# A change to a kernel

A Trainium2 kernel in raw Bass. Each change is traced through the code before it is run; then its result is given, and at the end why.

## The inputs

The reference program's inputs, by name, type and shape:

~~~text
x: float32 [6250, 256]
src: int32 [200000]
dst: int32 [200000]
L0_gnn_W: float32 [512, 256]
L0_gnn_b: float32 [256]
L0_mix_Wqkv: float32 [256, 768]
L0_mix_Wout: float32 [256, 256]
L0_mix_gamma: float32 [256]
L0_ffn_router_w: float32 [8, 256]
L0_ffn_w1: float32 [8, 256, 256]
L0_ffn_b1: float32 [8, 256]
L0_ffn_w2: float32 [8, 256, 256]
L0_ffn_b2: float32 [8, 256]
~~~

## The kernel

This version passes the check below. Parts that the changes do not touch are left out, as marked.

~~~python
from collections import namedtuple
from contextlib import ExitStack
import concourse.bass as bass
from concourse import mybir
F32 = mybir.dt.float32
F16 = mybir.dt.float16
I32 = mybir.dt.int32
U32 = mybir.dt.uint32
ALU = mybir.AluOpType
ACT = mybir.ActivationFunctionType
AX = mybir.AxisListType
P = 128
NODES = 6250
EDGES = 200000
D = 256
KC = D // P
HEADS = 8
DH = D // HEADS
EXPERTS = 8
# ... lines 20 to 24 left out
BLOCKS = -(-NODES // P)
# ... lines 26 to 31 left out
SETS = 12
GROUP_TILES, GROUP_SPAN = 2, 11
SET_GROUPS = P // GROUP_SPAN
SET_TILES = SET_GROUPS * GROUP_TILES
SET_ROWS = SET_GROUPS * GROUP_SPAN
DENSE_TILES = SETS * SET_TILES
GROUPS_IN_ALL = SETS * SET_GROUPS
# ... lines 39 to 42 left out
BUILD_BUFS = 3
# ... lines 44 to 79 left out
HEAD_LINKS = 32
ROUTE_LINKS, PICK_LINKS = 9, 7
B1_TILES, B2_TILES = 4, 3
B1_DENSE, B2_DENSE = 2.1, 2.7
BUILD_COST, HI_COST, FINISH_COST = 0.46, 0.23, 0.6
# ... lines 85 to 90 stand in the diff
Finish = namedtuple("Finish", "set")
def zone_start(z):
    return TILE_NODES * (DENSE_TILES + z * ZONE_TILES) - ZONE_BACK
def set_start(s):
    return s * SET_NODES - SET_BACK
def sum_col(node):
    return node + ZONE_BACK
def zone_ends(tiles):
    return [j // ZONE_TILES for j in tiles if j % ZONE_TILES == ZONE_TILES - 1 or j == GATHER_TILES - 1]
# ... lines 100 to 111 left out
    for kind, tiles, budget in (("b1", B1_TILES, B1_DENSE), ("b2", B2_TILES, B2_DENSE)):
# ... lines 113 to 123 left out
UNITS, B_TILES = plan_b()
B1_UNITS, B2_UNITS = UNITS[:BLOCKS], UNITS[BLOCKS:]
HEAD0_PARTS = [range(B_TILES + sum(HEAD0_TILES[:n]), B_TILES + sum(HEAD0_TILES[:n + 1])) for n in range(3)]
# ... lines 127 to 133 left out
assert STEPS[-1][2].stop == GATHER_TILES
def dense_uses(pieces):
    return [("set", p.set) for p in pieces if isinstance(p, Finish)]
def use_order():
    order = ["base", "place", "flag"]
    for u in B1_UNITS:
        order += [("xn", u.block), *dense_uses(u.before), *dense_uses(u.after)]
        order += [("zone", z) for z in zone_ends(u.tiles)]
# ... lines 142 to 149 stand in the diff
        if e == 1 and m + 1 < BLOCKS:
            order.append(("q", m + 1))
        if e == 2:
            order.append(("combine", m))
        if e == 3:
            order.append(("bias", m))
        order += [("zone", z) for z in zone_ends(tiles)]
        if e == EXPERTS - 1 and m + 1 < BLOCKS:
            order.append(("tokens", m + 1))
    return order
USE = {name: n for n, name in enumerate(use_order())}
# ... lines 161 to 167 left out
def gps_kernel(nc, x, src, dst, gnn_w, gnn_b, wqkv, wout, gamma, router_wt, w1, b1t, w2, b2, consts, out):
    with ExitStack() as ctx:
        def sb(name, cols, dt=F32, rows=P):
            return ctx.enter_context(nc.sbuf_tensor("sb_" + name, [rows, cols], dt))
        def bank(name):
            return ctx.enter_context(nc.psum_tensor("ps_" + name, [P, 512], F32))
        def sem(name):
            return ctx.enter_context(nc.semaphore(name))
# ... lines 176 to 180 left out
        proj = bank("proj")
        hidden = [bank("hidden0"), bank("hidden1")]
        expert = [bank("expert0"), bank("expert1")]
# ... lines 184 to 186 left out
        context = [hidden[0][:, c * 2 * P:c * 2 * P + P + 1] for c in range(KC)]
# ... lines 188 to 200 left out
        w_mix = sb("w_mix", KC * D)
# ... lines 202 to 219 left out
        far_deg = sb("far_deg", BLOCKS)
# ... lines 221 to 231 left out
        stage = sb("stage", 14 * D)
# ... lines 233 to 240 left out
        sums3 = sums[:, :].rearrange("p (k c) -> p k c", k=KC)
        w_kv3 = w_kv[:, :].rearrange("p (k c) -> p k c", k=KC)
        w_aq3 = w_aq[:, :].rearrange("p (k c) -> p k c", k=KC)
        w_nb3 = w_nb[:, :].rearrange("p (k c) -> p k c", k=KC)
        w_out3 = w_out[:, :].rearrange("p (k c) -> p k c", k=KC)
# ... lines 246 to 255 left out
        def halves(ap):
            return ap.rearrange("p (k c) -> p k c", k=KC)
# ... lines 258 to 264 left out
        g_out, g_square, mixed, partly, x_mid = (buf(arena, n, late) for n in (9, 10, 11, 12, 13))
        tokens = buf(arena, 14, late)
# ... lines 267 to 269 left out
        x_b = [buf(stage, 3), buf(stage, 4)]
        kv_b = [stage[:, 5 * D:7 * D], stage[:, 7 * D:9 * D]]
        k_max = buf(stage, 9)
        k_max_row = buf(stage, 10)
        k_max_wide = buf(stage, 11)
        ctx_sb = buf(stage, 12)
        ctx_t = buf(stage, 13)
        k_b = [buf(stage, n) for n in range(KV_BUFS)]
        v_first = KV_BUFS * D
# ... lines 279 to 285 stand in the diff
        dist = key_onehot[:, :].bitcast(F32)[:, 0:TILES]
        row_number, row_float = set_sb[0:1, 0:GROUP_SPAN], set_sb[0:1, GROUP_SPAN:2 * GROUP_SPAN]
        PLACE_SLOT = RING - 6
        place_row = ring[0:1, PLACE_SLOT * (2 * D + 1):RING * (2 * D + 1)].bitcast(F32)[:, 0:SETS * SET_ROWS]
# ... lines 290 to 302 left out
        inv_deg = small[:, 109:110]
        st6 = small[:, 110:116]
        mv = small[:, 116:118]
        sq_var = small[:, 118:120]
# ... lines 307 to 346 left out
        half_built, half_evicted = sem("half_built"), sem("half_evicted")
# ... lines 348 to 351 left out
        turn_filled, turn_read = sem("turn_filled"), sem("turn_read")
# ... lines 353 to 363 left out
        k_landed = [sem(f"k_landed{n}") for n in range(KV_BUFS)]
        k_shifted, k_exped, context_summed = sem("k_shifted"), sem("k_exped"), sem("context_summed")
        mix_filled, mix_ready = sem("mix_filled"), sem("mix_ready")
        xnt_landed = [sem("xnt_landed0"), sem("xnt_landed1")]
# ... lines 368 to 374 stand in the diff
        hidden_filled = sem("hidden_filled")
        hidden_act = sem("hidden_act")
        expert_filled = sem("expert_filled")
        expert_added = sem("expert_added")
        out_stored = [sem("out_stored0"), sem("out_stored1")]
        block = ctx.enter_context(nc.Block())
# ... lines 381 to 388 left out
        def _(sp):
# ... lines 390 to 421 left out
            for b in range(BLOCKS):
# ... lines 423 to 425 left out
                sp.wait_ge(turn_read, USE["xn", b] + 1)
# ... lines 427 to 460 left out
            for b in range(BLOCKS):
                if b + 2 < BLOCKS:
                    sp.wait_ge(proj_filled, 2 * b + 1)
# ... lines 464 to 472 left out
        def _(pool):
# ... lines 474 to 489 left out
            pool.tensor_tensor(
# ... lines 491 to 493 left out
                ALU.add).then_inc(place_row_made, 1)
# ... lines 495 to 520 left out
        def _(pe):
# ... lines 522 to 524 left out
            def sum_tiles(tiles):
                for j in tiles:
                    z, place = divmod(j, ZONE_TILES)
                    first, last = place == 0, j in (z * ZONE_TILES + ZONE_TILES - 1, GATHER_TILES - 1)
                    oh, rows = onehot3[:, j % OH_RING, :], ring3[:, j % RING, :]
                    if first:
                        if z == MAIN_ZONE:
                            pe.wait_ge(set_copied, SETS)
                        wait(pe, zone_copied, z if z < MAIN_ZONE else z - 1)
                    pe.wait_ge(landed[j % RING], (j // RING + 1) * 16)
                    pe.wait_ge(onehot_made, j // OH_BATCH + 1)
                    pe.matmul(zone_bank(z)[:, 0:D], oh, rows[:, 0:D], start=first, stop=False, skip_group_check=True)
                    pe.matmul(zone_bank(z)[:, 0:D + 1], oh, rows[:, D:2 * D + 1], start=False, stop=last,
                              skip_group_check=True).then_inc(tiles_used, 1)
            def turn(use, ins):
                pe.wait_ge(turn_read, USE[use])
# ... lines 541 to 543 left out
            def turn_zones(tiles):
                for z in zone_ends(tiles):
                    pe.wait_ge(zone_copied, z + 1)
                    turn(("zone", z), zone_sb[z % 2]).then_inc(turn_filled, 1)
            def dense(pieces):
                for p in pieces:
                    if isinstance(p, Build):
                        build_group(p.set * SET_GROUPS + p.group)
                    elif isinstance(p, Mult):
                        multiply(p.set, p.chunk)
                    else:
                        place_set(p.set)
            def build_group(g):
                pe.wait_ge(dense_onehots, g * GROUP_TILES // DOH_BATCH + 1)
                for h in (0, 1):
                    q = g * 2 + h
                    wait(pe, half_evicted, q - BUILD_BUFS + 1)
                    keys = HALF_KEYS[h]
                    for n in range(GROUP_TILES):
                        place = (g * GROUP_TILES + n) % DOH_RING
                        mm = pe.matmul(build[q % BUILD_BUFS][:, 0:keys.stop - keys.start], lo_onehot3[:, place, :],
                                       key_onehot3[:, place, keys], start=n == 0, stop=n == GROUP_TILES - 1,
                                       skip_group_check=True)
                    mm.then_inc(half_built, 1)
            def multiply(s, chunk):
                first_half = chunk.stop <= HALF_HI[0].stop
                pe.wait_ge(half_evicted, (s + 1) * SET_GROUPS * 2 - first_half)
                wait(pe, set_copied, s)
                for h in chunk:
                    pe.matmul(set_sum[0:SET_ROWS, 0:D], adj3[:, h, :], rows16[:, h, 0:D], start=h == 0, stop=False,
                              skip_group_check=True)
                    mm = pe.matmul(set_sum[0:SET_ROWS, 0:D + 1], adj3[:, h, :], rows16[:, h, D:2 * D + 1],
                                   start=False, stop=h == BLOCKS - 1, skip_group_check=True)
                if chunk.stop == BLOCKS:
                    mm.then_inc(set_summed, 1)
            def place_set(s):
                pe.wait_ge(set_copied, s + 1)
                pe.wait_ge(placed, s + 1)
                pe.wait_ge(turn_read, USE["set", s])
# ... lines 583 to 586 left out
                pe.matmul(turned[:, D:D + 1], to, set_sb[0:SET_ROWS, D:D + 1], start=True, stop=True,
                          skip_group_check=True).then_inc(turn_filled, 1)
            pe.wait_ge(far_chain, 1)
            pe.matmul(turned[:, 0:GROUPS_IN_ALL], ones[0:1, :], rel_wide[0:1, 0:DENSE_TILES:GROUP_TILES],
                      start=True, stop=True, skip_group_check=True).then_inc(turn_filled, 1)
            pe.wait_ge(place_row_made, 3)
            pe.wait_ge(turn_read, USE["place"])
            for s in range(SETS):
                mm = pe.matmul(turned[0:SET_ROWS, 2 * P + s:2 * P + s + 1],
                               place_row[:, s * SET_ROWS:(s + 1) * SET_ROWS], ones[0:1, 0:1],
                               start=True, stop=True, skip_group_check=True)
            mm.then_inc(turn_filled, 1)
            pe.wait_ge(far_reduced, 1)
            pe.wait_ge(turn_read, USE["flag"])
# ... lines 601 to 603 left out
            with pe.If(some_far > 0):
                with pe.Fori(0, FAR_ZONES) as z:
                    pe.wait_ge(pre_landed, (z + 1) * (16 * ZONE_TILES))
                    stand_alone(pe, passed)
                    with pe.Fori(0, BLOCKS) as w:
                        n = z * BLOCKS + w
                        pe.wait_ge(pre_onehots, n + 1)
                        for j in range(ZONE_TILES):
                            oh, rows = onehot3[:, j, :], ring3[:, j, :]
                            pe.matmul(zone_sum[0][:, 0:D], oh, rows[:, 0:D], start=j == 0, stop=False,
                                      skip_group_check=True)
                            mm = pe.matmul(zone_sum[0][:, 0:D + 1], oh, rows[:, D:2 * D + 1], start=False,
                                           stop=j == ZONE_TILES - 1, skip_group_check=True)
                        mm.then_inc(pre_summed, 1)
# ... lines 618 to 624 left out
            def keys_values(b):
                pe.wait_ge(turn_read, USE["xn", b] + 1)
                wait(pe, kv_copied, b - 1)
                for c in range(KC):
                    mm = pe.matmul(kv_bank[b % 2][:, :], halves(xnt_b[b % 2])[:, c, :], w_kv3[:, c, :],
                                   start=c == 0, stop=c == KC - 1)
                mm.then_inc(kv_filled, 1)
            for u in B1_UNITS:
                pe.wait_ge(xn_copied, u.block + 1)
                turn(("xn", u.block), xn_b).then_inc(turn_filled, 1)
# ... lines 635 to 644 left out
            pe.matmul(hidden[0][:, :], zeros[:, 0:P], zeros[:, 0:1].to_broadcast([P, 512]), start=True, stop=False,
                      skip_group_check=True)
            def add_context(b):
                n, rows = b % KV_BUFS, rows_of(b)
                pe.wait_ge(k_exped, b + 1)
                for c in range(KC):
# ... lines 651 to 662 stand in the diff
                for c in range(KC):
                    mm = pe.matmul(proj[:, :], halves(xnt[b % 2])[:, c, :], w_aq3[:, c, :],
                                   start=c == 0, stop=c == KC - 1)
                mm.then_inc(proj_filled, 1)
            def turn_q(b):
                pe.wait_ge(q_ready, b + 1)
                sets, zones = windows_of(b)
                if sets:
                    pe.wait_ge(set_added, sets[-1] + 1)
                if zones:
                    pe.wait_ge(zone_added, zones[-1] + 1)
                turn(("q", b), q_soft)
                parts = [(set_start(s), set_deg[:, s:s + 1]) for s in sets]
                parts += [(zone_start(z), zone_deg[:, z:z + 1]) for z in zones]
                for n, (start, degrees) in enumerate(parts):
                    move = start - b * P
# ... lines 679 to 694 stand in the diff
            def route(b):
                pe.wait_ge(turn_read, USE["logits", b])
                for c in range(KC):
                    mm = pe.matmul(turned[:, 0:EXPERTS], halves(tokens_t[b % 2])[:, c, :], router3[:, c, :],
                                   start=c == 0, stop=c == KC - 1, skip_group_check=True)
                mm.then_inc(turn_filled, 1)
            def turn_combine(b):
                pe.wait_ge(turn_read, USE["combine", b])
                pe.wait_ge(combine_made, b + 1)
                pe.transpose(turned[0:EXPERTS, 0:P], combine[b % 2], eye).then_inc(turn_filled, 1)
            def add_b2(b):
                pe.wait_ge(turn_read, USE["bias", b])
                pe.matmul(turned[:, 0:D], combine_t, b2_row[:, :], start=True, stop=True,
                          skip_group_check=True).then_inc(turn_filled, 1)
            def up(b, e):
# ... lines 710 to 712 left out
                for j in range(KC):
                    for c in range(KC):
                        mm = pe.matmul(hidden[e % 2][:, j * P:(j + 1) * P],
                                       w1_sb[:, e, c, j * P:(j + 1) * P], halves(tokens_t[b % 2])[:, c, :],
                                       start=c == 0, stop=c == KC - 1, skip_group_check=True)
                mm.then_inc(hidden_filled, 1)
            def down(n):
                e = n % EXPERTS
                pe.wait_ge(hidden_act, n + 1)
                wait(pe, expert_added, n - 1)
                for c in range(KC):
# ... lines 724 to 749 stand in the diff
                if e == 0:
                    route(m)
                if e == 2:
                    if nxt:
# ... lines 754 to 771 left out
        def _(act):
            def clear_sums(n):
# ... lines 774 to 776 left out
                act.activation(cols, zeros[:, 0:1].to_broadcast([P, cols.shape[1]]),
                               ACT.Copy).then_inc(sums_cleared, 1)
            for g in range(GROUPS):
                act.wait_ge(rstd_made, g + 1)
                for n in PIECES_OF[g]:
# ... lines 782 to 785 left out
                    if n < HI_ON_VECTOR:
                        act.wait_ge(xn_made, n + 1)
                        act.activation(rows16[:, PIECES[n].start:PIECES[n].stop, 0:D],
                                       xn_all[:, PIECES[n].start:PIECES[n].stop, :], ACT.Copy).then_inc(hi_made, 1)
# ... lines 790 to 793 left out
            with act.If(some_far > 0):
                with act.Fori(0, FAR_ZONES * BLOCKS) as n:
                    act.wait_ge(pre_summed, n + 2)
                    act.wait_ge(pre_added, n + 1)
                    act.activation(zone_sb[0][:, :], zone_sum[0][:, 0:D + 1], ACT.Copy).then_inc(pre_copied, 1)
                act.wait_ge(pre_added, FAR_ZONES * BLOCKS + 1)
            def copy_zones(tiles):
                for z in zone_ends(tiles):
                    act.wait_ge(tiles_used, min((z + 1) * ZONE_TILES, GATHER_TILES) + RING)
                    wait(act, zone_added, z - 1)
                    act.activation(zone_sb[z % 2][:, :], zone_bank(z)[:, 0:D + 1], ACT.Copy).then_inc(zone_copied, 1)
            def dense(pieces):
                for p in pieces:
                    if isinstance(p, Build):
                        for h in (0, 1):
                            q = (p.set * SET_GROUPS + p.group) * 2 + h
                            act.wait_ge(half_built, q + 1)
                            to = adj3[:, HALF_HI[h].start:HALF_HI[h].stop,
                                      p.group * GROUP_SPAN:(p.group + 1) * GROUP_SPAN]
                            keys = HALF_KEYS[h].stop - HALF_KEYS[h].start
                            act.activation(to, build[q % BUILD_BUFS][:, 0:keys].rearrange(
                                "p (h c) -> p h c", c=GROUP_SPAN), ACT.Copy).then_inc(half_evicted, 1)
                    elif isinstance(p, Mult) and p.chunk.stop == BLOCKS:
                        act.wait_ge(set_summed, p.set + 1)
                        if p.set:
                            act.wait_ge(turn_filled, USE["set", p.set - 1] + 1)
                        act.activation(set_sb[0:SET_ROWS, :], set_sum[0:SET_ROWS, 0:D + 1],
                                       ACT.Copy).then_inc(set_copied, 1)
# ... lines 822 to 826 left out
            for u in B1_UNITS:
                b = u.block
                act.wait_ge(turn_filled, USE["xn", b] + 1)
                wait(act, xnt_stored[b % 2], b // 2 * 16)
                act.activation(xnt_b[b % 2], turned[:, 0:D], ACT.Copy).then_inc(turn_read, 1)
                if b + 1 < BLOCKS:
                    make_xn(b + 1)
                dense(u.before)
# ... lines 835 to 837 left out
                act.activation(kv_b[b % 2], kv_bank[b % 2][:, :], ACT.Copy).then_inc(kv_copied, 1)
                copy_zones(u.tiles)
                dense(u.after)
            def exp_keys(b):
# ... lines 842 to 854 stand in the diff
            def copy_q(b):
                act.wait_ge(turn_filled, USE["q", b] + 1)
                act.activation(q_turned, turned[:, 0:D + 1], ACT.Copy).then_inc(turn_read, 1)
            def copy_tokens(b):
                act.wait_ge(turn_filled, USE["tokens", b] + 1)
                act.activation(tokens_t[b % 2], turned[:, 0:D], ACT.Copy).then_inc(turn_read, 1)
            def gelu(b, e):
                act.wait_ge(hidden_filled, b * EXPERTS + e + 1)
                act.wait_ge(expert_filled, b * EXPERTS + e + 1)
                for j in range(KC):
# ... lines 865 to 875 stand in the diff
                nxt, after = m + 1 < BLOCKS, m + 2 < BLOCKS
                copy_zones(tiles)
                if e == 2:
                    act.wait_ge(turn_filled, USE["combine", m] + 1)
                    act.activation(combine_t, turned[0:EXPERTS, 0:P], ACT.Copy).then_inc(turn_read, 1)
# ... lines 881 to 892 left out
        def _(dve):
            dve.sem_inc(pre_added, 1)
            class Chain:
                def __init__(self, done, before, links=0):
                    self.done, self.before, self.links = done, before, links
                def link(self, ins, meanwhile=None):
                    self.links += 1
                    ins.then_inc(self.done, 1)
                    if meanwhile:
                        next(meanwhile, None)
                    dve.wait_ge(self.done, self.before + self.links)
# ... lines 904 to 955 left out
            def measure_groups():
                by_group = (P, GROUPS_IN_ALL, GROUP_TILES)
                dve.wait_ge(turn_filled, USE["base"] + 1)
                dve.scalar_tensor_tensor(
# ... lines 960 to 962 left out
                    op0=ALU.add, op1=ALU.subtract).then_inc(turn_read, 1)
                dve.wait_ge(turn_read, USE["base"] + 1)
                dve.scalar_tensor_tensor(out=group_out, in0=group_rel, scalar=-1.0, in1=group_rel, op0=ALU.mult,
                                         op1=ALU.max).then_inc(dist_made, 1)
            def join_distances():
                dve.wait_ge(turn_filled, USE["place"] + 1)
                dve.tensor_scalar(place_col[0:SET_ROWS, :], turned[0:SET_ROWS, 2 * P:2 * P + SETS], REACH, None,
                                  ALU.add).then_inc(turn_read, 1)
                yield
                dve.wait_ge(dist_made, 3)
                dve.scalar_tensor_tensor(out=dist[:, 0:DENSE_TILES], in0=group_out, scalar=REACH - GROUP_REACH,
                                         in1=dist[:, 0:DENSE_TILES], op0=ALU.add, op1=ALU.max).then_inc(dist_made, 1)
# ... lines 975 to 981 left out
                dve.tensor_scalar(group_out, dist[:, 0:DENSE_TILES], REACH, -20000.0, ALU.is_gt,
                                  ALU.mult).then_inc(edge_chain, 1)
# ... lines 984 to 1028 left out
            with dve.If(some_far > 0):
# ... lines 1030 to 1035 left out
                with dve.Fori(0, FAR_ZONES) as z:
                    dve.tensor_scalar(far_now[:, :], far[:, bass.ds(z * ZONE_TILES, ZONE_TILES)], -1.0, None,
                                      ALU.add).then_inc(pre_chain, 1)
                    with dve.Fori(0, BLOCKS) as w:
# ... lines 1040 to 1051 left out
                        dve.tensor_tensor(far_deg[:, bass.ds(w, 1)], zone_sb[0][:, D:D + 1],
                                          far_deg[:, bass.ds(w, 1)], ALU.add).then_inc(pre_added, 1)
                        dve.wait_ge(pre_added, n + 2)
                    dve.wait_ge(pre_chain, z * (BLOCKS + 1) + BLOCKS + 1)
            dve.tensor_scalar(rel_pairs, rel_wide.unsqueeze(2).to_broadcast([P, TILES, 2]), REACH, None,
                              ALU.add).then_inc(rel_made, 1)
            dve.wait_ge(turn_filled, USE["place"] + 1)
# ... lines 1059 to 1076 left out
            def onehots(tiles):
                for j in tiles:
                    if j % OH_BATCH == 0:
                        make_onehots(j + LEAD)
                        yield
# ... lines 1082 to 1086 left out
            dve.tensor_tensor(group_rel, group_out, group_rel, ALU.add).then_inc(edge_chain, 1)
            dve.wait_ge(edge_chain, 2)
            dve.tensor_copy(lo_pairs3, src_lo.bitcast(I32).unsqueeze(2).to_broadcast([P, DENSE_TILES, 2]))
            dve.scalar_tensor_tensor(out=src_hi, in0=src_hi.bitcast(I32), scalar=float(GROUP_SPAN), in1=group_rel,
                                     op0=ALU.mult, op1=ALU.add).then_inc(edge_chain, 1)
            dve.wait_ge(edge_chain, 3)
            dve.tensor_scalar(rel_pairs[:, 0:DENSE_TILES, :], src_hi.unsqueeze(2).to_broadcast([P, DENSE_TILES, 2]),
                              GROUP_REACH, None, ALU.add).then_inc(edge_chain, 1)
# ... lines 1095 to 1108 left out
            def dense(pieces):
                for p in pieces:
                    if isinstance(p, Build):
                        t = (p.set * SET_GROUPS + p.group + 1) * GROUP_TILES
                        if t % DOH_BATCH == 0:
                            make_dense_onehots(t // DOH_BATCH - 1 + dense_lead)
                    elif isinstance(p, Mult):
                        if p.chunk.start == 0:
                            if p.set >= 2:
                                dve.wait_ge(turn_filled, USE["set", p.set - 2] + 1)
                            dve.tensor_scalar(place_onehot[p.set % 2][0:SET_ROWS, :], iota_w[0:SET_ROWS],
                                              place_col[0:SET_ROWS, p.set:p.set + 1], None,
                                              ALU.is_equal).then_inc(placed, 1)
                    else:
                        add_set(p.set)
            def add_set(s):
                dve.wait_ge(turn_filled, USE["set", s] + 1)
# ... lines 1126 to 1129 left out
                dve.tensor_tensor(window, turned3, window, ALU.add).then_inc(set_added, 1)
                dve.wait_ge(set_added, s + 1)
                stand_alone(dve, turn_read)
            def add_zones(tiles):
                for z in zone_ends(tiles):
                    dve.wait_ge(turn_filled, USE["zone", z] + 1)
                    wait(dve, zone_added, z)
                    first = sum_col(zone_start(z))
                    window = sums3[:, :, first:first + P]
                    dve.tensor_tensor(window, turned3, window, ALU.add).then_inc(turn_read, 1)
                    dve.tensor_copy(zone_deg[:, z:z + 1], zone_sb[z % 2][:, D:D + 1]).then_inc(zone_added, 1)
                    dve.wait_ge(turn_read, USE["zone", z] + 1)
# ... lines 1142 to 1157 left out
            dve.wait_ge(turn_filled, USE["k_col"] + 1)
            dve.tensor_reduce(k_col, turned3, AX.X, ALU.max).then_inc(turn_read, 1)
            dve.wait_ge(turn_read, USE["k_col"] + 1)
# ... lines 1161 to 1165 left out
            for c in range(KC):
                chain.link(dve.tensor_scalar(halves(k_max_wide)[:, c, :], ones[:, :], k_col[:, c:c + 1], None,
                                             ALU.mult))
            dve.wait_ge(turn_filled, USE["k_row"] + 1)
            dve.tensor_copy(k_max_row, turned[:, 0:D]).then_inc(turn_read, 1)
            dve.wait_ge(turn_read, USE["k_row"] + 1)
            def shift_keys(b):
                n, rows = b % KV_BUFS, rows_of(b)
                dve.wait_ge(k_landed[n], b // KV_BUFS * 32 + 32)
                dve.tensor_tensor(k_b[n][0:rows], k_b[n][0:rows], k_max_row[0:rows],
# ... lines 1176 to 1190 stand in the diff
                dve.tensor_tensor(self_part, proj[:, 0:D], bias_row[:, :], ALU.add)
                chain.link(dve.tensor_reduce(q_max, by_head(proj[:, D:2 * D]), AX.X, ALU.max))
                dve.tensor_tensor(by_head(q_soft), by_head(proj[:, D:2 * D]),
                                  q_max.unsqueeze(2).to_broadcast([P, HEADS, DH]),
                                  ALU.subtract).then_inc(proj_read, 1)
                assert chain.links == SPLIT_LINKS
            def soften_q(b):
                chain = Chain(q_chain, b * Q_LINKS, SPLIT_LINKS)
                dve.wait_ge(q_exped, b + 1)
                chain.link(dve.tensor_reduce(q_sum, by_head(q_soft), AX.X, ALU.add))
                chain.link(dve.reciprocal(q_sum, q_sum))
                dve.tensor_tensor(by_head(q_soft), by_head(q_soft),
                                  q_sum.unsqueeze(2).to_broadcast([P, HEADS, DH]), ALU.mult).then_inc(q_ready, 1)
            def invert_degrees(b, meanwhile=None):
                chain = Chain(head_chain, b * HEAD_LINKS)
                dve.wait_ge(turn_read, USE["q", b] + 1)
                chain.link(dve.tensor_tensor(inv_deg, q_turned[:, D:D + 1], far_deg[:, b:b + 1], ALU.add), meanwhile)
                chain.link(dve.tensor_scalar(inv_deg, inv_deg, 1.0, None, ALU.max), meanwhile)
                chain.link(dve.reciprocal(inv_deg, inv_deg), meanwhile)
                return chain
            def take_parts(b, chain, meanwhile=None):
# ... lines 1212 to 1217 stand in the diff
                dve.scalar_tensor_tensor(out=mixed, in0=proj[:, D:2 * D], scalar=mv[:, 0:1], in1=gamma_row[:, :],
                                         op0=ALU.subtract, op1=ALU.mult).then_inc(proj_read, 1)
            def find_norms(b, chain, meanwhile=None):
# ... lines 1221 to 1226 stand in the diff
                chain.link(dve.tensor_scalar(inv_norms[:, 0:1], inv_norms[:, 0:1], RSQRT_UNSCALE, 1.0 / NORM_FLOOR,
                                             ALU.mult, ALU.min), meanwhile)
            def join_parts(b, chain, meanwhile=None):
                dve.wait_ge(xin_landed[b % 2], b // 2 * 16 + 16)
                chain.link(dve.scalar_tensor_tensor(out=partly, in0=g_out, scalar=inv_norms[:, 0:1],
                                                    in1=x_in[b % 2], op0=ALU.mult, op1=ALU.add), meanwhile)
                chain.link(dve.scalar_tensor_tensor(out=x_mid, in0=mixed, scalar=inv_norms[:, 1:2], in1=partly,
                                                    op0=ALU.mult, op1=ALU.add), meanwhile)
                chain.link(dve.bn_stats(st6b, x_mid), meanwhile)
                stand_alone(dve, passed)
                chain.link(dve.bn_aggr(mvb, st6b), meanwhile)
                chain.link(dve.tensor_scalar(var_b, mvb[:, 1:2], LN_EPS, None, ALU.add), meanwhile)
            def make_tokens(b, chain, meanwhile=None):
                rsqrt_scaled(chain, var_b, inv_b, h_b, small_i[:, 26:27], meanwhile)
                chain.link(dve.tensor_scalar(inv_b, inv_b, RSQRT_UNSCALE, None, ALU.mult), meanwhile)
                dve.tensor_scalar(tokens, x_mid, mvb[:, 0:1], inv_b, ALU.subtract, ALU.mult).then_inc(tokens_ready, 1)
            def start_output(b, chain):
# ... lines 1244 to 1250 stand in the diff
                dve.tensor_copy(logits, turned[:, 0:EXPERTS]).then_inc(turn_read, 1)
                dve.wait_ge(turn_read, USE["logits", b] + 1)
                stand_alone(dve, passed)
                chain.link(dve.max(top8, logits), meanwhile)
# ... lines 1255 to 1257 left out
                chain.link(dve.scalar_tensor_tensor(out=rest, in0=pick1, scalar=-3.0e38, in1=logits,
                                                    op0=ALU.mult, op1=ALU.add), meanwhile)
# ... lines 1260 to 1265 left out
            def weigh(b):
# ... lines 1267 to 1271 left out
                dve.scalar_tensor_tensor(out=combine[b % 2], in0=pick2, scalar=route2, in1=comb_part,
                                         op0=ALU.mult, op1=ALU.add).then_inc(combine_made, 1)
                assert chain.links == ROUTE_LINKS
                dve.wait_ge(combine_made, b + 1)
            def add_expert(n):
# ... lines 1277 to 1279 left out
                dve.scalar_tensor_tensor(out=out_sb[b % 2], in0=expert[e % 2][:, 0:D],
                                         scalar=combine[b % 2][:, e:e + 1], in1=out_sb[b % 2],
                                         op0=ALU.mult, op1=ALU.add).then_inc(expert_added, 1)
            def add_bias(b):
                dve.wait_ge(turn_filled, USE["bias", b] + 1)
# ... lines 1285 to 1297 stand in the diff
            chain.link(ins, meanwhile)
            chain.link(dve.tensor_scalar(ctx_scale, ctx_scale, SCALE, None, ALU.mult), meanwhile)
            for c in range(KC):
                ins = dve.scalar_tensor_tensor(out=halves(ctx_sb)[:, c, :], in0=context[c][:, 0:P],
                                               scalar=ctx_scale[:, c:c + 1], in1=head_mask,
                                               op0=ALU.mult, op1=ALU.mult)
            chain.link(ins, meanwhile)
            dve.wait_ge(turn_filled, USE["context"] + 1)
            dve.tensor_copy(ctx_t, turned[:, 0:D]).then_inc(turn_read, 1)
# ... lines 1307 to 1325 stand in the diff
                nxt, after = m + 1 < BLOCKS, m + 2 < BLOCKS
                meanwhile = onehots(tiles)
                if e == 0:
                    pick(m, meanwhile)
# ... lines 1330 to 1397 left out
~~~

## The check

Each version is built for the chip and then run in the instruction-level simulator with its race detector on. The run must end, and the outputs must be finite and agree with the reference within bounds. A version can fail by a data race, a semaphore race, a deadlock, NaN or inf, wrong values, a read of memory that it has not written, or a refusal by the build. The simulator fills memory that was never written with NaN and refuses most reads of bytes that still belong to an earlier tile.

## Change 1, to the kernel above

~~~diff
--- before.py
+++ after.py
@@ -85,6 +85,7 @@
 HEAD0_TILES = (4, 4, 8)
 MAIN_RATE = 2.6
 EARLY_EXPERTS = 6
+PROJECT0, SOFTEN0, TURN_Q0, COPY_Q0, NEIGHBOURS0 = BLOCKS - 6, BLOCKS - 5, BLOCKS - 4, BLOCKS - 3, BLOCKS - 2
 Unit = namedtuple("Unit", "kind block tiles before after")
 Build = namedtuple("Build", "set group")
 Mult = namedtuple("Mult", "set chunk")
@@ -142,8 +143,10 @@
     order += ["k_col", "k_row"]
     for u in B2_UNITS:
         order += [*dense_uses(u.before), *dense_uses(u.after)] + [("zone", z) for z in zone_ends(u.tiles)]
-    order += [("zone", z) for z in zone_ends(HEAD0_PARTS[0])] + [("q", 0), "context"]
-    order += [("zone", z) for part in HEAD0_PARTS[1:] for z in zone_ends(part)] + [("tokens", 0)]
+        if u.block == TURN_Q0:
+            order.append(("q", 0))
+    order.append("context")
+    order += [("zone", z) for part in HEAD0_PARTS for z in zone_ends(part)] + [("tokens", 0)]
     for m, e, tiles in STEPS:
         if e == 0:
             order.append(("logits", m))
@@ -279,7 +282,7 @@
         v_b = [stage[:, v_first + n * (D + KC):v_first + (n + 1) * (D + KC)].rearrange("p (k c) -> p k c", k=KC)
                for n in range(KV_BUFS)]
         act_h = [buf(stage, n) for n in range(4)]
-        q_turned = stage[:, 4 * D:5 * D + 1]
+        q_turned = stage[:, 10 * D - (D + 2):10 * D - 1]
         combine_t = stage[0:EXPERTS, 6 * D:6 * D + P]
         rel_wide = stage[:, 14 * D - TILES:14 * D]
         key_number = stage[:, 5 * D:5 * D + KEY_COLS]
@@ -368,7 +371,8 @@
         xin_landed = [sem("xin_landed0"), sem("xin_landed1")]
         proj_filled, proj_read = sem("proj_filled"), sem("proj_read")
         q_chain, q_exped, q_ready = sem("q_chain"), sem("q_exped"), sem("q_ready")
-        head_chain = sem("head_chain")
+        head_chain, head0_chain = sem("head_chain"), sem("head0_chain")
+        neighbours0_filled, neighbours0_read = sem("neighbours0_filled"), sem("neighbours0_read")
         tokens_ready = sem("tokens_ready")
         route_chain, gap_made, tanh_made, combine_made = (
             sem("route_chain"), sem("gap_made"), sem("tanh_made"), sem("combine_made"))
@@ -651,12 +655,6 @@
                     mm = pe.matmul(context[c], k_b[n][0:rows, c * P:(c + 1) * P], v_b[n][0:rows, c, :],
                                    start=False, stop=b == BLOCKS - 1, skip_group_check=True)
                 mm.then_inc(context_summed, 1)
-            for u in B2_UNITS:
-                dense(u.before)
-                sum_tiles(u.tiles)
-                add_context(u.block)
-                dense(u.after)
-                turn_zones(u.tiles)
             def project(b):
                 pe.wait_ge(xnt_landed[b % 2], b // 2 * 16 + 16)
                 wait(pe, proj_read, 2 * b)
@@ -679,16 +677,35 @@
                     mm = pe.matmul(turned[:, D:D + 1], shifted16[:, P - move:2 * P - move], degrees,
                                    start=n == 0, stop=n == len(parts) - 1, skip_group_check=True)
                 mm.then_inc(turn_filled, 1)
+            def neighbours(b):
+                for c in range(KC):
+                    mm = pe.matmul(proj[:, 0:D], sums3[:, c, sum_col(b * P):sum_col(b * P) + P], w_nb3[:, c, :],
+                                   start=c == 0, stop=c == KC - 1, skip_group_check=True)
+                return mm
             def mix(b):
                 pe.wait_ge(turn_read, USE["q", b] + 1)
                 pe.wait_ge(proj_read, 2 * b + 1)
-                for c in range(KC):
-                    pe.matmul(proj[:, 0:D], sums3[:, c, sum_col(b * P):sum_col(b * P) + P], w_nb3[:, c, :],
-                              start=c == 0, stop=c == KC - 1, skip_group_check=True)
+                if b:
+                    neighbours(b)
+                else:
+                    pe.wait_ge(neighbours0_read, 1)
                 for c in range(KC):
                     mm = pe.matmul(proj[:, D:2 * D], halves(q_turned[:, 0:D])[:, c, :], w_mix3[:, c, :],
                                    start=c == 0, stop=c == KC - 1, skip_group_check=True)
                 mm.then_inc(proj_filled, 1)
+            for u in B2_UNITS:
+                dense(u.before)
+                sum_tiles(u.tiles)
+                add_context(u.block)
+                dense(u.after)
+                turn_zones(u.tiles)
+                if u.block == PROJECT0:
+                    project(0)
+                if u.block == TURN_Q0:
+                    turn_q(0)
+                if u.block == NEIGHBOURS0:
+                    pe.wait_ge(proj_read, 1)
+                    neighbours(0).then_inc(neighbours0_filled, 1)
             def turn_tokens(b):
                 pe.wait_ge(tokens_ready, b + 1)
                 turn(("tokens", b), tokens).then_inc(turn_filled, 1)
@@ -724,26 +741,24 @@
                     mm = pe.matmul(expert[e % 2][:, 0:D], halves(act_h[e % len(act_h)])[:, c, :], w2_sb[:, e, c, :],
                                    start=c == 0, stop=c == KC - 1, skip_group_check=True)
                 mm.then_inc(expert_filled, 1)
-            project(0)
-            sum_tiles(HEAD0_PARTS[0])
-            turn_zones(HEAD0_PARTS[0])
-            turn_q(0)
             pe.wait_ge(k_chain, 6)
             turn("context", ctx_sb).then_inc(turn_filled, 1)
-            sum_tiles(HEAD0_PARTS[1])
+            sum_tiles(HEAD0_PARTS[0])
             pe.wait_ge(turn_read, USE["context"] + 1)
-            pe.wait_ge(proj_read, 1)
+            pe.wait_ge(half_evicted, GROUPS_IN_ALL * 2)
             for c in range(KC):
-                mm = pe.matmul(proj[:, c * D:(c + 1) * D], halves(ctx_t)[:, c, :], w_out3[:, c, :],
+                mm = pe.matmul(hidden[1][:, c * D:(c + 1) * D], halves(ctx_t)[:, c, :], w_out3[:, c, :],
                                start=True, stop=True, skip_group_check=True)
             mm.then_inc(mix_filled, 1)
+            turn_zones(HEAD0_PARTS[0])
+            sum_tiles(HEAD0_PARTS[1])
             turn_zones(HEAD0_PARTS[1])
-            pe.wait_ge(mix_ready, 1)
+            pe.wait_ge(mix_ready, 2)
             mix(0)
             sum_tiles(HEAD0_PARTS[2])
             turn_zones(HEAD0_PARTS[2])
+            project(1)
             turn_tokens(0)
-            project(1)
             for m, e, tiles in STEPS:
                 nxt, after = m + 1 < BLOCKS, m + 2 < BLOCKS
                 sum_tiles(tiles)
@@ -842,13 +857,6 @@
                 n, rows = b % KV_BUFS, rows_of(b)
                 act.wait_ge(k_shifted, b + 1)
                 act.activation(k_b[n][0:rows], k_b[n][0:rows], ACT.Exp).then_inc(k_exped, 1)
-            exp_keys(0)
-            for u in B2_UNITS:
-                if u.block + 1 < BLOCKS:
-                    exp_keys(u.block + 1)
-                dense(u.before)
-                copy_zones(u.tiles)
-                dense(u.after)
             def exp_q(b):
                 act.wait_ge(proj_read, 2 * b + 1)
                 act.activation(q_soft, q_soft, ACT.Exp).then_inc(q_exped, 1)
@@ -865,11 +873,21 @@
                     ins = act.activation(halves(act_h[e % len(act_h)])[:, j, :], hidden[e % 2][:, j * P:(j + 1) * P],
                                          ACT.Gelu, bias=b1_col[:, e * KC + j:e * KC + j + 1])
                 ins.then_inc(hidden_act, 1)
-            exp_q(0)
-            copy_zones(HEAD0_PARTS[0])
-            copy_q(0)
-            copy_zones(HEAD0_PARTS[1])
-            copy_zones(HEAD0_PARTS[2])
+            exp_keys(0)
+            for u in B2_UNITS:
+                if u.block + 1 < BLOCKS:
+                    exp_keys(u.block + 1)
+                dense(u.before)
+                copy_zones(u.tiles)
+                dense(u.after)
+                if u.block == PROJECT0:
+                    exp_q(0)
+                if u.block == COPY_Q0:
+                    copy_q(0)
+            act.wait_ge(mix_filled, 1)
+            act.activation(w_mix[:, D:2 * D], hidden[1][:, D:2 * D], ACT.Copy).then_inc(mix_ready, 1)
+            for part in HEAD0_PARTS:
+                copy_zones(part)
             copy_tokens(0)
             exp_q(1)
             for m, e, tiles in STEPS:
@@ -1176,15 +1194,6 @@
                                   ALU.subtract).then_inc(k_shifted, 1)
             shift_keys(0)
             shift_keys(1)
-            for u in B2_UNITS:
-                for _ in onehots(u.tiles):
-                    pass
-                if u.block + 2 < BLOCKS:
-                    shift_keys(u.block + 2)
-                dense(u.before)
-                dense(u.after)
-                add_zones(u.tiles)
-            k_links = chain
             def split_projection(b):
                 chain = Chain(q_chain, b * Q_LINKS)
                 dve.wait_ge(proj_filled, 2 * b + 1)
@@ -1212,6 +1221,9 @@
                 dve.wait_ge(proj_filled, 2 * b + 2)
                 dve.scalar_tensor_tensor(out=g_out, in0=proj[:, 0:D], scalar=inv_deg, in1=self_part,
                                          op0=ALU.mult, op1=ALU.add)
+                take_mixed(b, chain, meanwhile)
+            def take_mixed(b, chain, meanwhile=None):
+                dve.wait_ge(proj_filled, 2 * b + 2)
                 chain.link(dve.bn_stats(st6, proj[:, D:2 * D]), meanwhile)
                 stand_alone(dve, passed)
                 chain.link(dve.bn_aggr(mv, st6), meanwhile)
@@ -1221,6 +1233,8 @@
                 chain.link(dve.tensor_scalar(g_out, g_out, 0.0, None, ALU.max), meanwhile)
                 chain.link(dve.tensor_tensor_reduce(g_square, g_out, g_out, 1.0, 0.0, ALU.mult, ALU.add,
                                                     sq_var[:, 0:1]), meanwhile)
+                scale_norms(b, chain, meanwhile)
+            def scale_norms(b, chain, meanwhile=None):
                 chain.link(dve.tensor_scalar(sq_var[:, 1:2], mv[:, 1:2], LN_EPS, None, ALU.add), meanwhile)
                 rsqrt_scaled(chain, sq_var, inv_norms, h2, small_i[:, 24:26], meanwhile)
                 dve.tensor_scalar(inv_norms[:, 1:2], inv_norms[:, 1:2], RSQRT_UNSCALE, None, ALU.mult)
@@ -1244,7 +1258,7 @@
                 dve.wait_ge(tokens_ready, b + 1)
                 wait(dve, out_stored[b % 2], b // 2 * 16)
                 chain.link(dve.tensor_tensor(out_sb[b % 2], x_mid, tokens, ALU.add))
-                assert chain.links == HEAD_LINKS
+                assert chain.links == HEAD_LINKS or not b
             def pick(b, meanwhile):
                 chain = Chain(route_chain, b * ROUTE_LINKS)
                 dve.wait_ge(turn_filled, USE["logits", b] + 1)
@@ -1285,13 +1299,36 @@
                 dve.wait_ge(expert_added, b * EXPERTS + 1)
                 dve.tensor_tensor(out_sb[b % 2], turned[:, 0:D], out_sb[b % 2], ALU.add).then_inc(turn_read, 1)
                 dve.wait_ge(turn_read, USE["bias", b] + 1)
-            split_projection(0)
-            for _ in onehots(HEAD0_PARTS[0]):
-                pass
-            add_zones(HEAD0_PARTS[0])
-            soften_q(0)
+            head0 = Chain(head0_chain, 0)
+            def take_neighbours():
+                dve.wait_ge(turn_read, USE["q", 0] + 1)
+                head0.link(dve.tensor_tensor(inv_deg, q_turned[:, D:D + 1], far_deg[:, 0:1], ALU.add))
+                head0.link(dve.tensor_scalar(inv_deg, inv_deg, 1.0, None, ALU.max))
+                head0.link(dve.reciprocal(inv_deg, inv_deg))
+                dve.wait_ge(neighbours0_filled, 1)
+                dve.scalar_tensor_tensor(out=g_out, in0=proj[:, 0:D], scalar=inv_deg, in1=self_part,
+                                         op0=ALU.mult, op1=ALU.add).then_inc(neighbours0_read, 1)
+                dve.wait_ge(neighbours0_read, 1)
+                head0.link(dve.tensor_scalar(g_out, g_out, 0.0, None, ALU.max))
+                head0.link(dve.tensor_tensor_reduce(g_square, g_out, g_out, 1.0, 0.0, ALU.mult, ALU.add,
+                                                    sq_var[:, 0:1]))
+            for u in B2_UNITS:
+                for _ in onehots(u.tiles):
+                    pass
+                if u.block + 2 < BLOCKS:
+                    shift_keys(u.block + 2)
+                dense(u.before)
+                dense(u.after)
+                add_zones(u.tiles)
+                if u.block == PROJECT0:
+                    split_projection(0)
+                if u.block == SOFTEN0:
+                    soften_q(0)
+                if u.block == NEIGHBOURS0:
+                    take_neighbours()
+            k_links = chain
             chain = k_links
-            meanwhile = onehots(HEAD0_PARTS[1])
+            meanwhile = onehots(HEAD0_PARTS[0])
             dve.wait_ge(context_summed, BLOCKS)
             for c in range(KC):
                 ins = dve.reciprocal(ctx_scale[:, c:c + 1], context[c][:, P:P + 1])
@@ -1307,19 +1344,21 @@
             for _ in meanwhile:
                 pass
             dve.wait_ge(mix_filled, 1)
-            dve.tensor_copy(w_mix[:, :], proj[:, :]).then_inc(mix_ready, 1)
+            dve.tensor_copy(w_mix[:, 0:D], hidden[1][:, 0:D]).then_inc(mix_ready, 1)
+            add_zones(HEAD0_PARTS[0])
+            for _ in onehots(HEAD0_PARTS[1]):
+                pass
             add_zones(HEAD0_PARTS[1])
-            dve.wait_ge(mix_ready, 1)
+            dve.wait_ge(mix_ready, 2)
             meanwhile = onehots(HEAD0_PARTS[2])
-            chain = invert_degrees(0, meanwhile)
-            take_parts(0, chain, meanwhile)
-            find_norms(0, chain, meanwhile)
-            join_parts(0, chain, meanwhile)
+            take_mixed(0, head0, meanwhile)
+            scale_norms(0, head0, meanwhile)
+            join_parts(0, head0, meanwhile)
             for _ in meanwhile:
                 pass
             add_zones(HEAD0_PARTS[2])
-            make_tokens(0, chain)
-            start_output(0, chain)
+            make_tokens(0, head0)
+            start_output(0, head0)
             split_projection(1)
             heads = {}
             for m, e, tiles in STEPS:
~~~

### Trace

1. Hunks in order.
   - Constants: BLOCKS = 49, so PROJECT0..NEIGHBOURS0 are units 43, 44, 45, 46, 47.
   - `use_order`: "q",0 moves into B2 unit 45; "context" precedes all three HEAD0 zone lists.
   - `q_turned`: stage columns 1024..1280 become 2302..2558.
   - Semaphores: new `head0_chain`, `neighbours0_filled`, `neighbours0_read`.
   - PE: B2 loop moved below `mix` and gains project(0), turn_q(0), neighbours(0); `neighbours` split from `mix`; the w_out product goes to bank `hidden[1]`; `mix_ready` wait 1 becomes 2; project(1) precedes turn_tokens(0).
   - ACT: B2 loop moved, gains exp_q(0), copy_q(0) and a copy of half of `hidden[1]` into `w_mix`.
   - DVE: B2 loop moved; `take_parts` and `find_norms` split; the `HEAD_LINKS` assert gains `or not b`; block 0's head runs on `head0 = Chain(head0_chain, 0)`.

2. Order of `turned`. PE in unit 45 runs dense, sum_tiles, add_context, dense, turn_zones, project (not this unit), turn_q(0). `use_order` lists dense uses, zones, then "q". Afterwards PE turns "context", then the zones of parts 0, 1, 2, then tokens; the list matches. Zones stay before "q" inside unit 45, so the indices agree.

3. Does the delayed copy_q in ACT unit 46 block anything? A zone turned in unit 46 waits for the "q" read. copy_zones for zone z needs its own tiles summed by PE and zone z-2 added. Dense pieces in unit 46 could matter, but the costs are about 132·0.46 + 12·49·0.23 + 12·0.6 = 203, against 49·2.1 = 103 in B1 and 2.7 a unit in B2, so dense work would run out near unit 37. The body of `plan_b` is left out. No cycle appears here.

4. Early block 0. PE unit 43: project(0) gives `proj_filled` 1. DVE unit 43: split_projection(0) gives `proj_read` 1. ACT unit 43: exp_q(0) gives `q_exped` 1. DVE unit 44: soften_q(0) gives `q_ready` 1. PE unit 45: turn_q(0). Each wait points to an earlier unit or to another engine's same unit in one direction. Whether SP has issued the load behind `xnt_landed[0]` by then stands in lines 427 to 460, which are left out.

5. `q_turned` at 2302..2558. It overlaps columns of `k_max` (2304..2559) but not `k_max_row` (from 2560). `k_max` feeds the "k_col" step before B2, and copy_q writes in unit 46, far behind it. `KV_BUFS` is left out; `k_max_row` at 10·D allows at most 4, which ends the v buffers at 8·256 + 8 = 2056. Clear of the new range.

6. `proj` with neighbours(0). PE waits `proj_read` 1, writes columns 0..255 and signals `neighbours0_filled`. DVE reads them into `g_out` and increments `neighbours0_read`. mix(0) writes columns 256..511 after `pe.wait_ge(neighbours0_read, 1)`. The `start` of mix clears bits over the bank and not data, as the Trainium skill's PSUM page states, and the first half is already consumed. Then `proj_filled` is 2, take_mixed(0) waits for 2, and `proj_read` becomes 2, which project(1) needs. The counts agree.

7. `hidden[1]` and `mix_ready`. Both readers wait only `mix_filled` 1: ACT `act.activation(w_mix[:, D:2 * D], hidden[1][:, D:2 * D], ...)` and DVE `dve.tensor_copy(w_mix[:, 0:D], hidden[1][:, 0:D])`. The halves are disjoint, but 512 fp32 columns are one bank. The Trainium skill's PSUM page says ScalarE and VectorE reads of one bank and quadrant at once raise a collision on the chip, reads against reads included. Nothing orders these two. Whether the check's detector counts a pair of reads is not shown. This is a possible bank conflict. The semaphore itself is sound: each engine adds one, and value 2 needs both.

8. ACT now waits `mix_filled` before copy_zones(part 0), while PE runs sum_tiles(part 0), 4 tiles, before the w_out product. A zone opening there past MAIN_ZONE needs zone z-2 copied, which ended in the B2 units. No cycle, unless zones are shorter than these tiles; ZONE_TILES is left out.

9. Chain counts for the head. `link` does `ins.then_inc(self.done, 1)` and then `dve.wait_ge(self.done, self.before + self.links)`. In the old code block 0 took `chain = invert_degrees(0, meanwhile)`, hence `Chain(head_chain, 0)`, and start_output asserted 32 links, so `head_chain` stood at 32 when block 1 began with `before` = 32. Its first link raised it to 33 and waited for 33.

10. The new code for block 0: take_neighbours, take_mixed, scale_norms, join_parts, make_tokens and start_output all receive `head0`, and every link increments `head0_chain`. Link values 1, 2, 3, ... on `head0_chain` with `before` = 0 are met in turn, so block 0 completes. Its count can differ from 32, which the `or not b` allows. `head_chain` stays at 0.

11. Does block 1 still start from 32? The printed `invert_degrees` has `chain = Chain(head_chain, b * HEAD_LINKS)` and no diff line touches it. For b = 1, `before` = 32. The first link is `chain.link(dve.tensor_tensor(inv_deg, q_turned[:, D:D + 1], far_deg[:, b:b + 1], ALU.add), meanwhile)`: `head_chain` goes to 1, then DVE waits for 33. Could another instruction supply the missing 32? The diff adds no increment of `head_chain`, and a left-out line cannot: in the passing version such increments would have made the exact waits of block 0 and block 1 loose. The block 1 call is in the left-out step loop, but the chain for blocks from 1 on has only this constructor, with `heads = {}` beside it. For b = 2 the base would be 64, equally unmet.

12. Consequence: DVE stops at its first head link of block 1, inside the steps of m = 0. onehots, add_zones and add_expert stop with it; PE then waits on `onehot_made` or `expert_added`, and ACT on PE. No engine raises `head_chain`, so the run cannot end. The assert in start_output does not catch it, because it counts 32 links for b = 1 at build time.

13. Weighing. The missing 32 increments are certain on every schedule. The pair of reads in one bank comes earlier but fails only if reads against reads are flagged. The forecast is a hang: DVE waiting for `head_chain` 33 with the value at 1.

Verdict before the run: it deadlocks (chance of passing: 4 in 100).

### Result

The version failed with a data race.

~~~text
PsumBankConflict: PSUM bank conflict (core 0): Activation READ(ps_hidden1) and the earlier DVE READ(ps_hidden1) both use PSUM bank 5, partitions 0-31, and nothing orders them: the earlier instruction is DVE instruction #611 and engine Activation is only synchronized with DVE instructions through #610.
Prior Instruction I-23546 : DVE TensorCopy wait:S[mix_filled]>=1 out=[dt.float32@sb_w_mix_set:[[512, 128], [1, 256]]] in=[dt.float32@ps_hidden1_set:[[512, 128], [1, 256]]]  update:S[mix_ready]++1
Current Instruction I-20063 : ACT Activation wait:S[mix_filled]>=1 out=[dt.float32@sb_w_mix_set+256:[[512, 128], [1, 256]]] in=[dt.float32@ps_hidden1_set+256:[[512, 128], [1, 256]], 0, 1, 0] func=ActivationFunctionType.Copy  update:S[mix_ready]++1
Prior Instruction Traceback:
  File
~~~

## Trying a fix

Step 7 names this fault: instruction #611, the DVE TensorCopy, and the ACT copy share bank 5 after `mix_filled`, and ACT is synchronized only through #610. ACT needs a wait on DVE's `mix_ready` increment. Steps 9 to 12's missing `head_chain` links are mended by running `head0` on it.

~~~diff
--- before.py
+++ after.py
@@ -372,5 +372,5 @@
         proj_filled, proj_read = sem("proj_filled"), sem("proj_read")
         q_chain, q_exped, q_ready = sem("q_chain"), sem("q_exped"), sem("q_ready")
-        head_chain, head0_chain = sem("head_chain"), sem("head0_chain")
+        head_chain = sem("head_chain")
         neighbours0_filled, neighbours0_read = sem("neighbours0_filled"), sem("neighbours0_read")
         tokens_ready = sem("tokens_ready")
@@ -886,4 +886,5 @@
                     copy_q(0)
             act.wait_ge(mix_filled, 1)
+            act.wait_ge(mix_ready, 1)
             act.activation(w_mix[:, D:2 * D], hidden[1][:, D:2 * D], ACT.Copy).then_inc(mix_ready, 1)
             for part in HEAD0_PARTS:
@@ -1259,5 +1260,5 @@
                 wait(dve, out_stored[b % 2], b // 2 * 16)
                 chain.link(dve.tensor_tensor(out_sb[b % 2], x_mid, tokens, ALU.add))
-                assert chain.links == HEAD_LINKS or not b
+                assert chain.links == HEAD_LINKS
             def pick(b, meanwhile):
                 chain = Chain(route_chain, b * ROUTE_LINKS)
@@ -1300,5 +1301,5 @@
                 dve.tensor_tensor(out_sb[b % 2], turned[:, 0:D], out_sb[b % 2], ALU.add).then_inc(turn_read, 1)
                 dve.wait_ge(turn_read, USE["bias", b] + 1)
-            head0 = Chain(head0_chain, 0)
+            head0 = Chain(head_chain, 0)
             def take_neighbours():
                 dve.wait_ge(turn_read, USE["q", 0] + 1)
~~~

ACT's own increment follows its new wait, so only DVE can supply the 1, and DVE's copy needs nothing later from ACT. Block 0 still makes the same 32 links, 5 of them in `take_neighbours`, so block 1 starts at 32 and the restored assert holds. The remaining risk is a fault in the early block 0 work that the stop hid, such as a left-out tenant of a buffer. Chance of passing: 80 in 100.

The patched version passed the check.

The run confirms that the two repairs together pass, though not on a chip. The added `act.wait_ge(mix_ready, 1)` cures the conflict and gives up the overlap of the two copies; separate banks, if one more is free, would keep it. The restored assert held, so block 0 makes 32 links. The separate `head0_chain` is given up; basing `invert_degrees` on `(b - 1) * HEAD_LINKS` would keep it. No run tested the `head_chain` repair alone.

## Why change 1 failed

Accesses to PSUM by two different engines must be ordered where they share a bank and quadrant, reads against reads included, whichever columns they touch. The rule is in the message and in the Trainium skill's PSUM page. Before the change one DVE instruction, `dve.tensor_copy(w_mix[:, :], proj[:, :])`, emptied the product's bank, so no second reader existed.

A chip could be harmed wherever the two reads overlap in time: the same page measures such ScalarE and VectorE reads raising `PSUM_COLLISION`, with wrong data read.

The second fault, by the printed lines, has its own rule: a chain's base must equal the increments its semaphore has received before the chain starts.

The trace in hindsight. Step 7 found the pair and the rule, then left it with "Whether the check's detector counts a pair of reads is not shown." The check lists a race detector, and the page cited in that very step counts two reads of one bank and quadrant. Step 13 then ranked the pair below the hang as "fails only if reads against reads are flagged". By step 13's own words the pair "comes earlier": the copies precede mix(0), and `invert_degrees` first needs `head_chain` at block 1.

Step 10 says of block 0 that "Its count can differ from 32"; the restored assert shows that it does not.

Steps 9 to 12 describe a second fault by the printed lines, though the call of `invert_degrees` for block 1 is in lines left out. The patched version mends it by running block 0's links on `head_chain`. The hang itself was never run, because the conflict stopped the failing version first and the patch mended both together.

To carry over. When a change splits the evacuation of one PSUM bank between ScalarE and VectorE and nothing orders the two reads, treat them as a conflict wherever they share a quadrant, even at disjoint columns, and rank it by where it falls in the run against any later hang.
